# Rework of the sparse path's start-up order, first-tile neighbour list and record-scatter schedule

A Trainium2 kernel in raw Bass, reviewed for correctness before it was run.

## The reference

~~~python
import numpy as np
import jax
import jax.numpy as jnp
def _softmax(x, axis=-1):
    return jax.nn.softmax(x, axis=axis)
def _gelu(x):
    return jax.nn.gelu(x, approximate=True)
def _silu(x):
    return jax.nn.silu(x)
def _sigmoid(x):
    return jax.nn.sigmoid(x)
def _layernorm(x, axis=-1, eps=1e-05):
    m = jnp.mean(x, axis=axis, keepdims=True)
    v = jnp.var(x, axis=axis, keepdims=True)
    return (x - m) / jnp.sqrt(v + eps)
def _scatter_add(tgt, idx, src, axis=0):
    return tgt.at[idx].add(src)
def _segment_sum(src, seg, n):
    return jax.ops.segment_sum(src, seg, n)
kernel_name = 'mk_adj_resnorm_d1_adj_r2_4501f5'
def setup_inputs(seed: int=0):
    np.random.seed(seed)
    _w = jnp.asarray
    def _rec_inputs():
        import jax
        import jax.numpy as jnp
        _gk = jax.random.key(seed)
        x = -9.806e-05 + 1 * jax.random.normal(jax.random.fold_in(_gk, 1), (8192, 128), jnp.float32)
        _w = (1.0 + jnp.arange(8192, dtype=jnp.float32)) ** (-0.5)
        _w = _w / _w.mean()
        _pij = jnp.clip(0.00195312 * _w[:, None] * _w[None, :], 0.0, 1.0)
        _a = jax.random.uniform(jax.random.fold_in(_gk, 2), (8192, 8192)) < _pij
        _af = _a.astype(jnp.float32)
        adj = _af
        return (x, adj)
    x, adj = _rec_inputs()
    def _L0_gnn_setup():
        import jax, jax.numpy as jnp
        import numpy as np
        N, IN, H, C = (2048, 128, 4, 32)
        HC = H * C
        EDGE_P = 0.008
        def _linear_params(key, fan_in, fan_out, bias=True):
            k1, k2 = jax.random.split(key)
            lim = 1.0 / np.sqrt(fan_in)
            W = jax.random.uniform(k1, (fan_in, fan_out), jnp.float32, -lim, lim)
            if not bias:
                return W
            b = jax.random.uniform(k2, (fan_out,), jnp.float32, -lim, lim)
            return (W, b)
        def _transformer_conv(x, adj, Wq, bq, Wk, bk, Wv, bv, Ws, bs, Wb):
            n = x.shape[0]
            q = (x @ Wq + bq).reshape(n, H, C)
            k = (x @ Wk + bk).reshape(n, H, C)
            v = (x @ Wv + bv).reshape(n, H, C)
            attn = jnp.einsum('nhc,mhc->hnm', q, k) / np.float32(np.sqrt(C))
            mask = adj == 0.0
            neg = jnp.where(mask[None], -jnp.inf, attn)
            m = jnp.max(neg, axis=-1, keepdims=True)
            all_inf = jnp.isneginf(m)
            e = jnp.where(mask[None], 0.0, jnp.exp(neg - jnp.where(all_inf, 0.0, m)))
            denom = jnp.sum(e, axis=-1, keepdims=True)
            alpha = e / jnp.where(denom == 0.0, 1.0, denom)
            out = jnp.einsum('hnm,mhc->hnc', alpha, v)
            out = jnp.transpose(out, (1, 2, 0)).reshape(n, C * H)
            x_r = x @ Ws + bs
            beta = jax.nn.sigmoid(jnp.concatenate([out, x_r, out - x_r], axis=-1) @ Wb)
            return beta * x_r + (1.0 - beta) * out
        key = jax.random.key(seed)
        ks = jax.random.split(key, 7)
        x = jax.random.normal(ks[0], (N, IN), jnp.float32)
        adj = (jax.random.uniform(ks[1], (N, N)) < EDGE_P).astype(jnp.float32)
        Wq, bq = _linear_params(ks[2], IN, HC)
        Wk, bk = _linear_params(ks[3], IN, HC)
        Wv, bv = _linear_params(ks[4], IN, HC)
        Ws, bs = _linear_params(ks[5], IN, HC)
        Wb = _linear_params(ks[6], 3 * HC, 1, bias=False)
        return dict(x=x, adj=adj, Wq=Wq, bq=bq, Wk=Wk, bk=bk, Wv=Wv, bv=bv, Ws=Ws, bs=bs, Wb=Wb)
    _L0_gnn_all = _L0_gnn_setup()
    _L0_gnn_in = {k: v for k, v in _L0_gnn_all.items() if k in ('Wq', 'bq', 'Wk', 'bk', 'Wv', 'bv', 'Ws', 'bs', 'Wb')}
    del _L0_gnn_all
    return {'x': x, 'adj': adj, 'L0_gnn_Wq': _L0_gnn_in['Wq'], 'L0_gnn_bq': _L0_gnn_in['bq'], 'L0_gnn_Wk': _L0_gnn_in['Wk'], 'L0_gnn_bk': _L0_gnn_in['bk'], 'L0_gnn_Wv': _L0_gnn_in['Wv'], 'L0_gnn_bv': _L0_gnn_in['bv'], 'L0_gnn_Ws': _L0_gnn_in['Ws'], 'L0_gnn_bs': _L0_gnn_in['bs'], 'L0_gnn_Wb': _L0_gnn_in['Wb']}
def reference(x, adj, L0_gnn_Wq, L0_gnn_bq, L0_gnn_Wk, L0_gnn_bk, L0_gnn_Wv, L0_gnn_bv, L0_gnn_Ws, L0_gnn_bs, L0_gnn_Wb):
    import jax
    import jax.numpy as jnp
    def _L0_gnn_ref(x, adj, Wq, bq, Wk, bk, Wv, bv, Ws, bs, Wb):
        import jax, jax.numpy as jnp
        import numpy as np
        N, IN, H, C = (2048, 128, 4, 32)
        HC = H * C
        EDGE_P = 0.008
        def _linear_params(key, fan_in, fan_out, bias=True):
            k1, k2 = jax.random.split(key)
            lim = 1.0 / np.sqrt(fan_in)
            W = jax.random.uniform(k1, (fan_in, fan_out), jnp.float32, -lim, lim)
            if not bias:
                return W
            b = jax.random.uniform(k2, (fan_out,), jnp.float32, -lim, lim)
            return (W, b)
        def _transformer_conv(x, adj, Wq, bq, Wk, bk, Wv, bv, Ws, bs, Wb):
            n = x.shape[0]
            q = (x @ Wq + bq).reshape(n, H, C)
            k = (x @ Wk + bk).reshape(n, H, C)
            v = (x @ Wv + bv).reshape(n, H, C)
            attn = jnp.einsum('nhc,mhc->hnm', q, k) / np.float32(np.sqrt(C))
            mask = adj == 0.0
            neg = jnp.where(mask[None], -jnp.inf, attn)
            m = jnp.max(neg, axis=-1, keepdims=True)
            all_inf = jnp.isneginf(m)
            e = jnp.where(mask[None], 0.0, jnp.exp(neg - jnp.where(all_inf, 0.0, m)))
            denom = jnp.sum(e, axis=-1, keepdims=True)
            alpha = e / jnp.where(denom == 0.0, 1.0, denom)
            out = jnp.einsum('hnm,mhc->hnc', alpha, v)
            out = jnp.transpose(out, (1, 2, 0)).reshape(n, C * H)
            x_r = x @ Ws + bs
            beta = jax.nn.sigmoid(jnp.concatenate([out, x_r, out - x_r], axis=-1) @ Wb)
            return beta * x_r + (1.0 - beta) * out
        return _transformer_conv(x, adj, Wq, bq, Wk, bk, Wv, bv, Ws, bs, Wb)
    x = _layernorm(x + _L0_gnn_ref(x, adj, L0_gnn_Wq, L0_gnn_bq, L0_gnn_Wk, L0_gnn_bk, L0_gnn_Wv, L0_gnn_bv, L0_gnn_Ws, L0_gnn_bs, L0_gnn_Wb), axis=-1)
    return x
_drawn_inputs = setup_inputs
def setup_inputs(seed=0):
    import zlib
    import numpy as np
    out = dict(_drawn_inputs(seed))
    spreads = {}
    factors = {'L0_gnn_bq': 21.456, 'L0_gnn_bk': 64.0}
    for name, (base, spread) in spreads.items():
        noise = np.random.default_rng([zlib.crc32(name.encode()), seed]).standard_normal(out[name].shape)
        drawn = base * np.exp(spread * noise) if base else spread * noise
        out[name] = jnp.asarray(drawn.astype(out[name].dtype))
    for name, factor in factors.items():
        out[name] = (out[name] * factor).astype(out[name].dtype)
    return out
~~~

## The kernel before

This version passed the check below.

Parts that the change does not touch are left out, as marked.

~~~python
import concourse.bass as bass
from concourse import mybir
from contextlib import ExitStack
F32 = mybir.dt.float32
BF16 = mybir.dt.bfloat16
U32 = mybir.dt.uint32
I32 = mybir.dt.int32
ALU = mybir.AluOpType
ACT = mybir.ActivationFunctionType
AX = mybir.AxisListType.X
P = 128
N = 8192
D = 128
H, C = 4, 32
T = N // P
SCALE = float(C) ** -0.5
EPS = 1e-5
MASKED = -1e30
FLOOR = -1e29
TINY = 1e-30
GROUP = 4
GROUPS = T // GROUP
PARTS = 4
PART = N // PARTS
ADJ_RING = PARTS + 1
SLABS = 16
WORD = N // SLABS
SLABS_A_PART = SLABS // PARTS
LEVELS = 3
CODE = 512
BASE = 127 * CODE
USED = -4.0e7
FIRST_PACK = 7
WINDOWS = [[2, 3], [4, 5, 6, 7]] + [list(range(t, t + 8)) for t in range(8, T, 8)]
WINDOW = 8
SCAN_FROM = WINDOWS[1][0]
LISTED = [0, 74, 61, 57, 49, 42, 40, 38, 34, 35, 34, 28, 33, 30, 28, 28, 28, 27, 26, 23, 23, 23, 24, 22, 22, 24, 23, 21,
          23, 21, 21, 19, 21, 21, 19, 17, 20, 21, 21, 18, 20, 19, 17, 22, 18, 19, 19, 17, 19, 16, 19, 22, 21, 17, 16, 21,
          19, 17, 17, 17, 17, 14, 16, 17]
SLOTS = [0, 74, 61, 39, 49, 31, 27, 23, 35, 25, 23, 21, 19, 17, 16, 14, 28, 19, 17, 15, 14, 13, 12, 10,
         24, 16, 14, 13, 12, 11, 10, 8, 21, 14, 13, 12, 11, 10, 9, 7, 22, 14, 12, 11, 9, 8, 7, 6,
         22, 12, 11, 10, 9, 8, 7, 6, 19, 12, 10, 9, 8, 7, 6, 5]
TOP = 80
MAX_S = 24
RING = 3
RECS = 10
STAGES = 8
REC = 212
LIST_AT = D
NODE_AT = D + TOP
DEGREE_MAX = 1023
GATHER_US = 1.3
SCAN_US = 15.0
LEAD = 4
BEHIND = 4
def chunks(p):
    n = -(-SLOTS[p] // MAX_S)
    return [SLOTS[p] // n + (c < SLOTS[p] % n) for c in range(n)]
def n_chunks(p):
    return len(chunks(p))
UNITS = [(p, c) for p in range(1, T) for c in range(n_chunks(p))]
UNIT_OF = {pc: k for k, pc in enumerate(UNITS)}
SIZES = [chunks(p)[c] for p, c in UNITS]
WINDOW_OF = {t: w for w, tiles in enumerate(WINDOWS) for t in tiles}
def scan_plan():
    at, t, credit = {}, WINDOWS[1][0], 0.0
    for k, (p, c) in enumerate(UNITS):
        credit = min(credit + GATHER_US * (SIZES[k] + (2 if c == 0 else 0)) / SCAN_US, 1.5)
        if credit >= 1 and t < T:
            at[k], t, credit = t, t + 1, credit - 1
    return at
SCAN_AT = scan_plan()
LISTED_AT = {t: k for k, t in SCAN_AT.items()}
KEYS_AT = {LISTED_AT[tiles[-1]]: w for w, tiles in enumerate(WINDOWS) if w > 0}
RANK_AT = {k + 1: w for k, w in KEYS_AT.items()}
PLACE_AT = {k + 2: w for k, w in KEYS_AT.items()}
SCATTER_AT = {min(k + 4, UNIT_OF[WINDOWS[w][0], 0] - 1): w for k, w in KEYS_AT.items()}
def load_plan():
    at = {}
    scattered = {w: k for k, w in SCATTER_AT.items()}
    for p in range(WINDOWS[1][0], T):
        k = max(scattered[WINDOW_OF[p]], UNIT_OF[max(p - LEAD, 1), 0])
        at.setdefault(k, []).append(p)
    return at
LOAD_AT = load_plan()
def multi_upto(p):
    return sum(n_chunks(v) > 1 for v in range(1, p + 1))
def first_slot(p, c):
    return sum(chunks(p)[:c])
def slots_landed(k):
# ... lines 91 to 99 left out
def gnn_resnorm_kernel(nc, x, adj, Wq, bq, Wk, bk, Wv, bv, Ws, bs, Wb, x_cols, out):
    outer = ExitStack()
    with outer:
        kv_dram = nc.dram_tensor("kv_rows", (N, 2 * D), F32, kind="Internal").ap()
        rec_dram = nc.dram_tensor("node_records", (N, REC), F32, kind="Internal").ap()
        def keep(name, shape, dt):
            return outer.enter_context(nc.sbuf_tensor(name, shape, dt))
# ... lines 107 to 120 left out
def sparse_tiles(nc, x, adj, Wq, bq, Wk, bk, Wv, bv, Ws, bs, Wb, kv_dram, x_cols, rec_dram, ident, gate_w, eps_col, tile_list,
                 n_dense, w_all, b_row, bk_col, bq_col, ones, out):
    ctx = ExitStack()
    with ctx:
        def sb(name, shape, dt):
            return ctx.enter_context(nc.sbuf_tensor("s_" + name, shape, dt))
        def bank(name, width=512):
            return ctx.enter_context(nc.psum_tensor("s_" + name, [P, width], F32))
        def sem(name):
            return ctx.enter_context(nc.semaphore("s_" + name))
# ... lines 131 to 269 left out
        POOL_CONSTS = 24 + len(steps) + len(WINDOWS) + (T - 1) + (WINDOW - 1)
        def need(eng, sem, value):
            if value > 0:
                eng.wait_ge(sem, value)
        block = ctx.enter_context(nc.Block())
        @block.sync
        def _(sp):
# ... lines 277 to 282 left out
            for k, w in enumerate((Wq, Ws)):
                sp.dma_start(w_all[:, (2 + k) * D:(3 + k) * D], w).then_inc(weights_in, 16)
            for k, b in enumerate((bq, bs)):
                sp.dma_start(b_row[0:1, (2 + k) * D:(3 + k) * D], b.rearrange("(a c) -> a c", a=1)).then_inc(weights_in, 16)
            sp.dma_start(wb_row[:], Wb.rearrange("c a -> a c")).then_inc(weights_in, 16)
            sp.dma_start(bk_col[:], bk.rearrange("(c a) -> c a", a=1)).then_inc(weights_in, 16)
            sp.dma_start(bq_col[:], bq.rearrange("(c a) -> c a", a=1)).then_inc(weights_in, 16)
            sp.dma_start(rec_in[:, 1, 0:D], x[P:2 * P, :]).then_inc(rec_loaded[1], 16)
            def place_x(w):
                first, n = WINDOWS[w][0], len(WINDOWS[w])
                if w >= 2:
                    sp.wait_ge(scattered[w - 2], 16 * len(WINDOWS[w - 2]))
                sp.dma_start(rec[:, w % 2, 0:n, 0:D], x[first * P:(first + n) * P, :].rearrange("(j p) c -> p j c", p=P)
                             ).then_inc(x_placed[w], 16)
            def load_adj(q):
                t, h = 1 + q // PARTS, q % PARTS
                sp.wait_ge(masked, q - ADJ_RING + 1)
                sp.dma_start(adj_in[:, q % ADJ_RING], adj[t * P:(t + 1) * P, h * PART:(h + 1) * PART]
                             ).then_inc(adj_loaded[q % ADJ_RING], 16)
            def load_record(p):
                sp.wait_ge(scattered[WINDOW_OF[p]], 16 * len(WINDOWS[WINDOW_OF[p]]))
                need(sp, y_stored[p % RECS], 16 * ((p - 1) // RECS))
                sp.dma_start(rec_in[:, p % RECS], rec_dram[p * P:(p + 1) * P, :]).then_inc(rec_loaded[p % RECS], 16)
            for w in range(2):
                place_x(w)
            q = ADJ_RING
            for g in range(GROUPS):
                row = g * GROUP * P
                sp.wait_ge(kv_ready, 2 * (g + 1))
                sp.dma_start(kv_dram[row:row + GROUP * P, :].rearrange("(j p) c -> p j c", p=P),
                             kv_stage[:, g % STAGES]).then_inc(kv_stored[g % STAGES], 16)
                if FIRST_PACK <= g < FIRST_PACK + 2 * PARTS:
                    load_adj(q)
                    q += 1
            while q < PARTS * SCAN_FROM + ADJ_RING:
                load_adj(q)
                q += 1
            for p in WINDOWS[0]:
                load_record(p)
            place_x(2)
            for k in range(len(UNITS)):
                if k in SCATTER_AT and SCATTER_AT[k] + 2 < len(WINDOWS):
                    place_x(SCATTER_AT[k] + 2)
                for p in LOAD_AT.get(k, []):
                    load_record(p)
                if k in SCAN_AT:
                    while q < min(PARTS * (SCAN_AT[k] + 1) + ADJ_RING, PARTS * (T - 1)):
                        load_adj(q)
                        q += 1
            for r in range(RECS):
                sp.wait_ge(y_stored[r], 16 * sum(p % RECS == r for p in range(1, T)))
        @block.gpsimd
        def _(pool):
            nc.gpsimd.memset(ident[:], 0.0).then_inc(consts, 1)
# ... lines 337 to 339 left out
            nc.gpsimd.memset(place_w[:], 1.0).then_inc(consts, 1)
            pool.wait_ge(consts, 5)
            nc.gpsimd.affine_select(out=ident[:], in_=ident[:], compare_op=ALU.not_equal, fill=1.0, base=0,
                                    pattern=[[-1, P]], channel_multiplier=1).then_inc(consts, 1)
            pool.wait_ge(consts, 6)
            nc.gpsimd.iota(words[64:65, :], pattern=[[0, 2], [-1, WORD // 2]], base=WORD // 2 - 1, channel_multiplier=0,
                           allow_small_or_imprecise_dtypes=True).then_inc(consts, 1)
            pool.wait_ge(consts, 7)
            nc.gpsimd.iota(order[:], pattern=[[-1, T]], base=T, channel_multiplier=0,
                           allow_small_or_imprecise_dtypes=True).then_inc(consts, 1)
            pool.wait_ge(consts, 8)
            nc.gpsimd.iota(node_id[:], pattern=[[P, T]], base=0, channel_multiplier=1).then_inc(consts, 1)
            pool.wait_ge(consts, 9)
            nc.gpsimd.iota(node_key[:], pattern=[[-P, T]], base=N - 1, channel_multiplier=-1,
                           allow_small_or_imprecise_dtypes=True).then_inc(consts, 1)
# ... lines 355 to 361 left out
            nc.gpsimd.memset(one_col[:], 1.0).then_inc(consts, 1)
            nc.gpsimd.memset(floor_col[:], float(1 << 24)).then_inc(consts, 1)
            nc.gpsimd.memset(left_over[:, 0:1], 0.0).then_inc(consts, 1)
            nc.gpsimd.memset(not_below[:, 0:1], 0.0).then_inc(consts, 1)
            nc.gpsimd.memset(slot_step[:], 0.0).then_inc(consts, 1)
            nc.gpsimd.memset(rec[:, :, :, D:], 0.0).then_inc(consts, 1)
            for t in range(1, T):
                nc.gpsimd.memset(listed[:, t:t + 1], float(8 * list_rounds(t))).then_inc(consts, 1)
            nc.gpsimd.memset(slot_last[:, 1:2], float(SLOTS[1])).then_inc(consts, 1)
            for tiles in WINDOWS:
                nc.gpsimd.memset(slot_last[:, tiles[0]:tiles[-1] + 1], float(SLOTS[tiles[-1]])).then_inc(consts, 1)
            for k in range(WINDOW - 1):
                nc.gpsimd.memset(rank_edge[:, k:k + 1], float(P * (k + 1))).then_inc(consts, 1)
            pool.wait_ge(consts, 23)
            for tiles, k, step in steps:
                nc.gpsimd.memset(slot_step[:, tiles[0]:tiles[-1] + 1, k:k + 1], float(step)).then_inc(consts, 1)
            pool.wait_ge(consts, POOL_CONSTS)
            last_node = pool.to_reg(N - 1)
            def scatter_records(w):
                pool.wait_ge(x_placed[w], 16)
                pool.wait_ge(spots_ready, w + 1)
                for j, t in enumerate(WINDOWS[w]):
                    nc.gpsimd.indirect_dma_start(
                        out=rec_dram[:, :], out_offset=bass.IndirectOffsetOnAxis(ap=spot[:, t:t + 1], axis=0),
                        in_=rec[:, w % 2, j], in_offset=None,
                        bounds_check=last_node, oob_is_err=False).then_inc(scattered[w], 16)
            def store_rows(p):
                r = p % RECS
                pool.wait_ge(y_ready, p)
                nc.gpsimd.indirect_dma_start(
                    out=out[:, :], out_offset=bass.IndirectOffsetOnAxis(ap=rec_in_u[:, r, NODE_AT:NODE_AT + 1], axis=0),
                    in_=y_out[:, r], in_offset=None,
                    bounds_check=last_node, oob_is_err=False).then_inc(y_stored[r], 16)
            for b in range(STAGES):
                pool.wait_ge(kv_stored[b], 16 * (GROUPS // STAGES))
            pool.wait_ge(first_listed, 1)
            for k, (p, c) in enumerate(UNITS):
                if k == 1:
                    scatter_records(0)
                if k in SCATTER_AT:
                    scatter_records(SCATTER_AT[k])
                if c == 0 and p > 1:
                    pool.wait_ge(rec_loaded[p % RECS], rec_loads(p))
                need(pool, summed, k + 1 - RING)
                for s in range(SIZES[k]):
                    col = LIST_AT + first_slot(p, c) + s
                    nc.gpsimd.indirect_dma_start(
                        out=kv[:, k % RING, s], out_offset=None, in_=kv_dram[:, :],
                        in_offset=bass.IndirectOffsetOnAxis(ap=rec_in_u[:, p % RECS, col:col + 1], axis=0),
                        bounds_check=last_node, oob_is_err=False).then_inc(gathered[k % RING], 16)
                if c == n_chunks(p) - 1 and p > BEHIND:
                    store_rows(p - BEHIND)
            for p in range(T - BEHIND, T):
                store_rows(p)
        @block.tensor
        def _(pe):
            def project_kv(g):
                pe.wait_ge(x_loaded[g // 4], 16)
                for half in range(2):
                    b = 2 * g + half
                    need(pe, kv_ready, b + 1 - 4)
                    for j in range(2):
                        k = g * GROUP + 2 * half + j
                        last = nc.tensor.matmul(ps_kv[b % 4][:, j * 2 * D:(j + 1) * 2 * D], xT[:, k * P:(k + 1) * P],
                                                w_all[:, 0:2 * D], start=True, stop=True)
                    last.then_inc(kv_summed, 1)
            def pack_part(t, h):
                w, k = ps_w[t % 2], part_no(t, h)
                if h == 0:
                    need(pe, words_checked, t - 2)
                    nc.tensor.matmul(w[:], place_w[:], place[:], start=True, stop=False)
                pe.wait_ge(masked, k + 1)
                for s in range(SLABS_A_PART):
                    slab = h * SLABS_A_PART + s
                    last = nc.tensor.matmul(w[:], bit_w[:, SLABS - 1 - slab], mask[:, k % 2, s * WORD:(s + 1) * WORD],
                                            start=False, stop=(slab == SLABS - 1))
                last.then_inc(part_packed, 1)
            def pack_words(t):
                for h in range(PARTS):
                    pack_part(t, h)
            def spread_keys(w):
# ... lines 443 to 445 left out
                for b in range(0, n, 4):
                    m = min(n - b, 4)
                    last = nc.tensor.matmul(ps_key[:, b * P:(b + m) * P], ones_sq[:],
                                            diag[:, b:b + m].rearrange("p a c -> p (a c)"), start=True, stop=True)
                last.then_inc(keys_spread, 1)
            def turn_rows(p):
                pe.wait_ge(rec_loaded[p % RECS], rec_loads(p))
                need(pe, xs_ready, p - 1)
                nc.tensor.transpose(ps_x[:, 0:P], rec_in[:, p % RECS, 0:D], ident[:]).then_inc(rows_turned, 1)
            def project_qr(p):
                pe.wait_ge(xs_ready, p)
                need(pe, q_used, p - 2)
                nc.tensor.matmul(ps_q[p % 2][:, 0:2 * D], ones[:], b_row[0:1, 2 * D:4 * D], start=True, stop=False)
                nc.tensor.matmul(ps_q[p % 2][:, 0:2 * D], xs[:, p % 2], w_all[:, 2 * D:4 * D], start=False,
                                 stop=True).then_inc(q_ready, 1)
            pe.wait_ge(consts, 6)
            pe.wait_ge(kv_weights, 16 * 4)
            nc.tensor.matmul(ps_key[:, 0:2 * D], ones[:], b_row[0:1, 0:2 * D], start=True, stop=True).then_inc(bias_spread, 1)
            pe.wait_ge(places_ready, 1)
            pe.wait_ge(bits_ready, 1)
            for g in range(GROUPS):
                if g == 1:
                    pe.wait_ge(bias_copied, 1)
                project_kv(g)
                k = g - FIRST_PACK
                if 0 <= k < PARTS * 2:
                    pack_part(1 + k // PARTS, k % PARTS)
            pe.wait_ge(kv_ready, 2 * GROUPS)
            pe.wait_ge(gate_summed, 1)
            nc.tensor.matmul(ps_x[:, 0:2 * D], ones[:], gw_row[:], start=True, stop=True).then_inc(gate_spread, 1)
            pack_words(3)
            pe.wait_ge(gate_ready, 1)
            turn_rows(1)
            project_qr(1)
            pe.wait_ge(consts, 12)
            spread_keys(0)
            pack_words(4)
            for k, (p, c) in enumerate(UNITS):
                if c == 0 and p + 1 < T:
                    turn_rows(p + 1)
                scan = k in SCAN_AT and SCAN_AT[k] + 1 < T
                if scan:
                    pack_part(SCAN_AT[k] + 1, 0)
                    pack_part(SCAN_AT[k] + 1, 1)
                if c == 0 and p + 1 < T:
                    project_qr(p + 1)
                if scan:
# ... lines 493 to 495 left out
                for s in range(SIZES[k]):
                    last = nc.tensor.matmul(acc[:, c * D:(c + 1) * D], ident[:], kv[:, k % RING, s, D:2 * D],
                                            start=(s == 0), stop=(s == SIZES[k] - 1))
                last.then_inc(summed, 1)
                if k in RANK_AT:
                    spread_keys(RANK_AT[k])
            pe.wait_ge(over_ready, 1)
            nc.tensor.matmul(ps_x[0:1, 0:T], one_col[:], over[:], start=True, stop=True).then_inc(over_summed, 1)
        @block.scalar
        def _(act):
            act.preload_act_table_set("natural_log_exp_and_others")
            def mask_part(t, h):
                q = part_no(t, h)
                act.wait_ge(adj_loaded[q % ADJ_RING], 16 * (q // ADJ_RING + 1))
                need(act, part_packed, q - 1)
                nc.scalar.activation(mask[:, q % 2], adj_in[:, q % ADJ_RING], ACT.Sign,
                                     accum_out=edges[:, t, h:h + 1]).then_inc(masked, 1)
            def check_words(t):
                act.wait_ge(words_taken, t)
                nc.scalar.activation(word_sign[:], ps_w[t % 2][:], ACT.Sign, bias=floor_col[:],
# ... lines 516 to 519 left out
            def rank_window(w):
                n = len(WINDOWS[w])
                act.wait_ge(keys_spread, w + 1)
                for t in WINDOWS[w]:
                    act.drain()
                    last = nc.scalar.activation(signs[:, 0:n * P], ps_key[:, 0:n * P], ACT.Sign, bias=neg_key[:, t:t + 1],
                                                accum_out=ahead[:, t:t + 1])
                last.then_inc(ranked, 1)
            def copy_xs(p):
                act.wait_ge(rows_turned, p)
                need(act, q_ready, p - 2)
                nc.scalar.copy(xs[:, p % 2], ps_x[:, 0:P]).then_inc(xs_ready, 1)
            def copy_r(p):
                act.wait_ge(q_ready, p)
                nc.scalar.copy(o_r[:, p % RING, D:2 * D], ps_q[p % 2][:, D:2 * D]).then_inc(r_copied, 1)
# ... lines 535 to 537 left out
                nc.scalar.activation(e[p % 2][:, 0:w], sc[:, H:H + w], ACT.Exp, scale=SCALE).then_inc(expd, 1)
            def gate_exp(p):
                r = p % 2
                act.wait_ge(z_ready, p)
                nc.scalar.activation(ez[:, r:r + 1], z[:, r:r + 1], ACT.Exp, scale=-1.0).then_inc(ez_ready, 1)
            def spread_of_y(p):
                r = p % 2
                act.wait_ge(var_ready, p)
                nc.scalar.activation(lnv[:], mv[:, r, 1:2], ACT.Ln, bias=eps_col[:])
                act.drain()
                nc.scalar.activation(rstd[:, r:r + 1], lnv[:], ACT.Exp, scale=-0.5).then_inc(rstd_ready, 1)
            act.wait_ge(x_loaded[0], 16)
            for q in range(ADJ_RING):
                act.dma_start(adj_in[:, q], adj[(1 + q // PARTS) * P:(2 + q // PARTS) * P,
                                                q % PARTS * PART:(q % PARTS + 1) * PART]).then_inc(adj_loaded[q], 16)
            act.wait_ge(consts, 6)
            for s in range(SLABS):
                last = nc.scalar.mul(bit_w[:, s], ident[:], float(CODE << s))
            last.then_inc(bits_ready, 1)
            mask_tile(1)
            act.wait_ge(consts, 19)
            mask_tile(2)
            check_words(1)
            mask_tile(3)
            check_words(2)
            copy_xs(1)
            copy_r(1)
            check_words(3)
            rank_window(0)
            mask_tile(4)
            for k, (p, c) in enumerate(UNITS):
                t = SCAN_AT.get(k, T)
                scan = t + 1 < T
                if scan:
                    mask_part(t + 1, 0)
                    mask_part(t + 1, 1)
                if c == 0 and p + 1 < T:
                    copy_xs(p + 1)
                exp_chunk(k)
# ... lines 577 to 597 left out
        def _(dve):
            def score_chunk(k):
# ... lines 600 to 622 left out
                nc.vector.tensor_tensor(sc_sh, sc_sh, peak[:, r, c].unsqueeze(1).to_broadcast([P, s, H]),
                                        ALU.subtract).then_inc(shifted, 1)
            def weigh_chunk(k):
                p, c = UNITS[k]
# ... lines 627 to 629 left out
                e_sh = e[r][:, 0:s * H].rearrange("p (s h) -> p s h", h=H)
                nc.vector.tensor_tensor(v, v, e_sh.unsqueeze(3).to_broadcast([P, s, H, C]), ALU.mult).then_inc(weighted, 1)
                last = nc.vector.tensor_reduce(dens[:, r, c], e[r][:, 0:s * H].rearrange("p (s h) -> p h s", h=H), AX,
                                               ALU.add)
                if c == n_chunks(p) - 1:
                    last.then_inc(q_used, 1)
            def take_words(t):
                w = ps_w[t % 2]
                dve.wait_ge(part_packed, part_no(t, PARTS - 1) + 1)
                nc.vector.max(wtop[:, 0:8], w[:])
                dve.drain()
                for k in range(1, list_rounds(t)):
                    last = nc.vector.match_replace(words[:], wtop[:, 8 * k - 8:8 * k], w[:] if k == 1 else words[:], USED)
                    if k == 1:
                        last.then_inc(words_taken, 1)
                    dve.drain()
                    nc.vector.max(wtop[:, 8 * k:8 * k + 8], words[:])
                    dve.drain()
            def list_edges(t):
# ... lines 649 to 666 left out
                dve.drain()
                nc.vector.tensor_scalar(whigh[:, 0:n], wlev[:, LEVELS - 1, 0:n].bitcast(I32), 0x7F800000, None,
                                        ALU.bitwise_and)
                all_cand = cand[:, 0:LEVELS * n]
                nc.vector.scalar_tensor_tensor(out=all_cand.rearrange("p (l n) -> p l n", l=LEVELS), in0=wexp[:, :, 0:n],
                                               scalar=float(CODE),
                                               in1=wpos[:, 0:n].unsqueeze(1).to_broadcast([P, LEVELS, n]),
                                               op0=ALU.mult, op1=ALU.add)
                dve.drain()
                nc.vector.tensor_tensor_reduce(out=spare[:, 0:n], in0=wlev[:, LEVELS - 1, 0:n], in1=whigh[:, 0:n].bitcast(F32),
                                               scale=1.0, scalar=0.0, op0=ALU.subtract, op1=ALU.max,
                                               accum_out=left_over[:, t:t + 1])
                for k in range(rounds):
                    nc.vector.max(top[:, 8 * k:8 * k + 8], all_cand)
                    dve.drain()
                    if k + 1 < rounds:
                        nc.vector.match_replace(all_cand, top[:, 8 * k:8 * k + 8], all_cand, 0.0)
                        dve.drain()
                if t > 1 and w >= 2 and t == WINDOWS[w][0]:
                    dve.wait_ge(scattered[w - 2], 16 * len(WINDOWS[w - 2]))
                m = min(n, width)
                if m < width:
                    nc.vector.memset(slot[:, LIST_AT + m:LIST_AT + width], float(N))
                last = nc.vector.tensor_scalar(slot[:, LIST_AT:LIST_AT + m], top[:, 0:m], -1.0, float(BASE + N - 1),
                                               ALU.mult, ALU.add)
                if t == 1:
                    nc.vector.tensor_copy(slot[:, NODE_AT:NODE_AT + 1], node_id[:, 1:2])
                    last.then_inc(first_listed, 1)
                nc.vector.tensor_scalar(spare[:, 0:n], top[:, 0:n], float(BASE), 0.0, ALU.is_lt, ALU.add,
                                        accum_out=unused[:, t:t + 1])
            def make_keys(w):
                tiles, n = slice(WINDOWS[w][0], WINDOWS[w][-1] + 1), len(WINDOWS[w])
                dve.drain()
                nc.vector.tensor_reduce(degree[:, tiles], edges[:, tiles], AX, ALU.add)
                dve.drain()
                nc.vector.tensor_scalar(key[:, tiles], degree[:, tiles], float(DEGREE_MAX), float(N), ALU.min, ALU.mult)
                dve.drain()
                nc.vector.tensor_tensor(key[:, tiles], key[:, tiles], node_key[:, tiles], ALU.add)
                dve.drain()
                nc.vector.tensor_scalar(neg_key[:, tiles], key[:, tiles], -1.0, None, ALU.mult)
                nc.vector.tensor_tensor(diag[:, 0:n], ident[:].unsqueeze(1).to_broadcast([P, n, P]),
                                        key[:, tiles].unsqueeze(2).to_broadcast([P, n, P]),
                                        ALU.mult).then_inc(diag_ready, 1)
            def find_spots(w):
                first, n = WINDOWS[w][0], len(WINDOWS[w])
# ... lines 712 to 717 left out
            def join_chunks(p):
# ... lines 719 to 722 left out
                nc.vector.tensor_tensor(below[:, r, 0:n], peak[:, r, 0:n], mtop[:].unsqueeze(1).to_broadcast([P, n, H]),
                                        ALU.subtract).then_inc(below_ready, 1)
            def attend(p):
                r, o, n = p % 2, p % RING, n_chunks(p)
                sums, total = acc[:, 0:D], dens[:, r, 0]
                dve.drain()
                dve.wait_ge(summed, UNIT_OF[p, n - 1] + 1)
                if n > 1:
                    dve.wait_ge(share_ready, multi_upto(p))
# ... lines 732 to 750 left out
                nc.vector.tensor_tensor_reduce(out=junk[:], in0=o_r[:, o], in1=gate_w[:], scale=1.0, scalar=0.0,
                                               op0=ALU.mult, op1=ALU.add, accum_out=z[:, r:r + 1]).then_inc(z_ready, 1)
                nc.vector.tensor_tensor(diff[:], o_r[:, o, D:2 * D], o_r[:, o, 0:D], ALU.subtract)
                nc.vector.tensor_tensor(base[:], rec_in[:, p % RECS, 0:D], o_r[:, o, 0:D], ALU.add)
# ... lines 755 to 767 left out
            def normalize(p):
# ... lines 769 to 771 left out
                nc.vector.tensor_scalar(y_out[:, p % RECS], y[:], mv[:, r, 0:1], rstd[:, r:r + 1], ALU.subtract,
                                        ALU.mult).then_inc(y_ready, 1)
            dve.wait_ge(consts, 7)
            nc.vector.memset(place[0:1, :], -float(1 << 24))
# ... lines 776 to 778 left out
            def add_kv_bias(g):
                need(dve, kv_stored[g % STAGES], 16 * (g // STAGES))
                for half in range(2):
                    b = 2 * g + half
                    dve.wait_ge(kv_summed, b + 1)
                    nc.vector.tensor_tensor(kv_stage[:, g % STAGES, 2 * half:2 * half + 2],
                                            ps_kv[b % 4].rearrange("p (j c) -> p j c", j=2),
                                            b_kv[:].unsqueeze(1).to_broadcast([P, 2, 2 * D]), ALU.add).then_inc(kv_ready, 1)
            dve.wait_ge(bias_spread, 1)
            nc.vector.tensor_copy(b_kv[:], ps_key[:, 0:2 * D]).then_inc(bias_copied, 1)
            dve.drain()
            for g in range(GROUPS):
                add_kv_bias(g)
                if g == FIRST_PACK + PARTS + 1:
                    take_words(1)
                if g == FIRST_PACK + PARTS + 3:
                    dve.wait_ge(consts, POOL_CONSTS)
                    list_edges(1)
            dve.wait_ge(weights_in, 16 * 7)
            nc.vector.tensor_tensor(gw_row[0:1, 0:D], wb_row[0:1, 0:D], wb_row[0:1, 2 * D:3 * D], ALU.add)
            nc.vector.tensor_tensor(gw_row[0:1, D:2 * D], wb_row[0:1, D:2 * D], wb_row[0:1, 2 * D:3 * D],
                                    ALU.subtract).then_inc(gate_summed, 1)
            take_words(2)
            list_edges(2)
            dve.wait_ge(gate_spread, 1)
            nc.vector.tensor_copy(gate_w[:], ps_x[:, 0:2 * D]).then_inc(gate_ready, 1)
            take_words(3)
            list_edges(3)
            make_keys(0)
            find_spots(0)
            for k, (p, c) in enumerate(UNITS):
                score_chunk(k)
                if c == 0 and p > 1:
                    attend(p - 1)
                if k in SCAN_AT:
                    take_words(SCAN_AT[k])
                weigh_chunk(k)
                if c == 0 and p > 1:
# ... lines 817 to 865 left out
def dense_tiles(nc, x, adj, kv_dram, x_cols, ident, gate_w, eps_col, tile_list, n_dense, w_all, b_row, bk_col, bq_col, ones,
                out):
    SW = 1024
    SG = N // SW
    EW = 2048
    TW = 512
    TG = N // TW
    ctx = ExitStack()
    with ctx:
        def sb(name, shape, dt):
            return ctx.enter_context(nc.sbuf_tensor(name, shape, dt))
        def ps(name, shape, dt):
            return ctx.enter_context(nc.psum_tensor(name, shape, dt))
        def sem(name):
            return ctx.enter_context(nc.semaphore("d_" + name))
# ... lines 881 to 946 left out
        def _(sp):
            sp.dma_start(kT[:], x_cols).then_inc(xT_in, 16)
            n = count(sp)
            with sp.Fori(0, n) as i:
                tile = sp.value_load(tile_list[0:1, bass.ds(i, 1)], min_val=0, max_val=T - 1)
                row = sp.snap(tile * P)
                sp.wait_ge(pen_ready, i)
                sp.dma_start(adj_in[:], adj[bass.ds(row, P), :]).then_inc(adj_loaded, 16)
                sp.wait_ge(y_ready, i)
                sp.dma_start(x_in[:], x[bass.ds(row, P), :]).then_inc(rows_loaded, 16)
# ... lines 957 to 961 left out
        def _(pe):
# ... lines 963 to 970 left out
            with pe.Fori(0, n) as i:
# ... lines 972 to 979 left out
                def scores(h):
                    for g in range(SG):
                        pe.wait_ge(masked, H * SG * i + (h * SG + g - 1)) if h * SG + g >= 2 else None
                        for k in range(SW // 512):
                            col = g * SW + k * 512
                            last = nc.tensor.matmul(ps_s[g % 2][:, k * 512:(k + 1) * 512], qT[h * C:(h + 1) * C, :],
                                                    kT[h * C:(h + 1) * C, col:col + 512], start=True, stop=True)
                        last.then_inc(scored, 1)
                scores(0)
                for h in range(H):
# ... lines 990 to 993 left out
                    for g in range(TG + 1):
                        step = TG * (H * i + h) + g
                        if g < TG:
                            pe.wait_ge(expd, (N // EW) * (H * i + h) + g * TW // EW + 1)
                            for k in range(TW // P):
                                col = g * TW + k * P
                                last = nc.tensor.transpose(ps_w[g % 2][:, k * P:(k + 1) * P],
                                                           sc[:, h % 2, col:col + P], ident[:])
                            last.then_inc(turned, 1)
                        if g > 0:
                            pe.wait_ge(wT_ready, step)
                            for k in range(TW // P):
                                b = (g - 1) * (TW // P) + k
                                last = nc.tensor.matmul(ps_o[:, h * C:(h + 1) * C],
                                                        wT[:, (g - 1) % 2, k * P:(k + 1) * P],
                                                        v_rows[:, b, h * C:(h + 1) * C], start=(b == 0),
                                                        stop=(b == T - 1))
                            last.then_inc(summed, 1)
                pe.wait_ge(z_ready, i + 1)
                pe.sem_inc(turn, 1)
        @block.scalar
        def _(act):
            act.preload_act_table_set("natural_log_exp_and_others")
            act.wait_ge(adj_loaded, 16)
            act.dma_start(v_rows[:], kv_dram[:, D:2 * D].rearrange("(b p) c -> p b c", p=P)).then_inc(v_in, 16)
            for g in range(N // 512):
# ... lines 1020 to 1049 left out
        def _(dve):
            n = count(dve)
            with dve.Fori(0, n) as i:
                dve.wait_ge(adj_loaded, 16 * i + 16)
                nc.vector.tensor_scalar(pen[:], adj_in[:], 0.0, MASKED, ALU.is_equal, ALU.mult).then_inc(pen_ready, 1)
                dve.drain()
                for h in range(H):
                    for g in range(SG):
# ... lines 1058 to 1060 left out
                        nc.vector.tensor_tensor_reduce(
                            out=sc[:, h % 2, g * SW:(g + 1) * SW], in0=ps_s[g % 2][:], in1=pen[:, g * SW:(g + 1) * SW],
                            scale=1.0, scalar=FLOOR, op0=ALU.add, op1=ALU.max,
                            accum_out=gmax[:, h, g:g + 1]).then_inc(masked, 1)
                    dve.drain()
                    nc.vector.tensor_reduce(z[:], gmax[:, h], AX, ALU.max)
                    dve.drain()
                    nc.vector.tensor_scalar(shift[:, h:h + 1], z[:], -SCALE, None, ALU.mult).then_inc(shift_ready, 1)
                dve.wait_ge(expd, (N // EW) * H * (i + 1))
                nc.vector.tensor_reduce(den[:], dsum[:], AX, ALU.add)
# ... lines 1071 to 1102 left out
_INS = ['x', 'adj', 'L0_gnn_Wq', 'L0_gnn_bq', 'L0_gnn_Wk', 'L0_gnn_bk', 'L0_gnn_Wv', 'L0_gnn_bv', 'L0_gnn_Ws',
        'L0_gnn_bs', 'L0_gnn_Wb']
def kernel(**inputs):
# ... lines 1106 to 1111 left out
    for name in _INS:
        a = _np.ascontiguousarray(inputs[name])
        arrays[f"in_{name}"] = a
        args.append(nc.dram_tensor(f"in_{name}", a.shape, _mybir.dt.from_np(a.dtype), kind="ExternalInput").ap())
    cols = _np.ascontiguousarray(inputs['x'].T)
    arrays["in_x_cols"] = cols
    args.append(nc.dram_tensor("in_x_cols", cols.shape, _mybir.dt.from_np(cols.dtype), kind="ExternalInput").ap())
    args.append(nc.dram_tensor("out_rows", (8192, 128), _mybir.dt.float32, kind="ExternalOutput").ap())
# ... lines 1120 to 1123 left out
~~~

## The change

The change lets the first gathers start sooner. Tile 1's neighbour list is written in four pieces as the top-8 rounds produce them, and the gather queue waits for only the piece it needs. Start-up work is reordered: one adjacency tile is loaded early, the gate weights are spread sooner, and tile 1's query projection comes before tiles 2 and 3 are packed. Record scatters follow a new plan that runs them at most six units after their window's keys and no later than their consumers allow, with window 0 at unit 2.

~~~diff
--- before.py
+++ after.py
@@ -29,9 +29,9 @@
 LEVELS = 3
 CODE = 512
 BASE = 127 * CODE
 USED = -4.0e7
-FIRST_PACK = 7
+FIRST_PACK = 9
 WINDOWS = [[2, 3], [4, 5, 6, 7]] + [list(range(t, t + 8)) for t in range(8, T, 8)]
 WINDOW = 8
 SCAN_FROM = WINDOWS[1][0]
 LISTED = [0, 74, 61, 57, 49, 42, 40, 38, 34, 35, 34, 28, 33, 30, 28, 28, 28, 27, 26, 23, 23, 23, 24, 22, 22, 24, 23, 21,
@@ -73,9 +73,17 @@
 LISTED_AT = {t: k for k, t in SCAN_AT.items()}
 KEYS_AT = {LISTED_AT[tiles[-1]]: w for w, tiles in enumerate(WINDOWS) if w > 0}
 RANK_AT = {k + 1: w for k, w in KEYS_AT.items()}
 PLACE_AT = {k + 2: w for k, w in KEYS_AT.items()}
-SCATTER_AT = {min(k + 4, UNIT_OF[WINDOWS[w][0], 0] - 1): w for k, w in KEYS_AT.items()}
+def scatter_plan():
+    at = {2: 0}
+    for k, w in KEYS_AT.items():
+        last = UNIT_OF[WINDOWS[w][0] - 1, 0] - (w > 1)
+        if w + 2 < len(WINDOWS):
+            last = min(last, LISTED_AT[WINDOWS[w + 2][0]] - 1)
+        at[min(k + 6, last)] = w
+    return at
+SCATTER_AT = scatter_plan()
 def load_plan():
     at = {}
     scattered = {w: k for k, w in SCATTER_AT.items()}
     for p in range(WINDOWS[1][0], T):
@@ -295,34 +303,31 @@
                 sp.dma_start(rec[:, w % 2, 0:n, 0:D], x[first * P:(first + n) * P, :].rearrange("(j p) c -> p j c", p=P)
                              ).then_inc(x_placed[w], 16)
             def load_adj(q):
                 t, h = 1 + q // PARTS, q % PARTS
-                sp.wait_ge(masked, q - ADJ_RING + 1)
+                need(sp, masked, q - ADJ_RING + 1)
                 sp.dma_start(adj_in[:, q % ADJ_RING], adj[t * P:(t + 1) * P, h * PART:(h + 1) * PART]
                              ).then_inc(adj_loaded[q % ADJ_RING], 16)
             def load_record(p):
                 sp.wait_ge(scattered[WINDOW_OF[p]], 16 * len(WINDOWS[WINDOW_OF[p]]))
                 need(sp, y_stored[p % RECS], 16 * ((p - 1) // RECS))
                 sp.dma_start(rec_in[:, p % RECS], rec_dram[p * P:(p + 1) * P, :]).then_inc(rec_loaded[p % RECS], 16)
             for w in range(2):
                 place_x(w)
-            q = ADJ_RING
+            q = PARTS
             for g in range(GROUPS):
                 row = g * GROUP * P
                 sp.wait_ge(kv_ready, 2 * (g + 1))
                 sp.dma_start(kv_dram[row:row + GROUP * P, :].rearrange("(j p) c -> p j c", p=P),
                              kv_stage[:, g % STAGES]).then_inc(kv_stored[g % STAGES], 16)
-                if FIRST_PACK <= g < FIRST_PACK + 2 * PARTS:
-                    load_adj(q)
-                    q += 1
             while q < PARTS * SCAN_FROM + ADJ_RING:
                 load_adj(q)
                 q += 1
             for p in WINDOWS[0]:
                 load_record(p)
             place_x(2)
             for k in range(len(UNITS)):
-                if k in SCATTER_AT and SCATTER_AT[k] + 2 < len(WINDOWS):
+                if k in SCATTER_AT and 2 < SCATTER_AT[k] + 2 < len(WINDOWS):
                     place_x(SCATTER_AT[k] + 2)
                 for p in LOAD_AT.get(k, []):
                     load_record(p)
                 if k in SCAN_AT:
@@ -393,14 +398,13 @@
                     in_=y_out[:, r], in_offset=None,
                     bounds_check=last_node, oob_is_err=False).then_inc(y_stored[r], 16)
             for b in range(STAGES):
                 pool.wait_ge(kv_stored[b], 16 * (GROUPS // STAGES))
-            pool.wait_ge(first_listed, 1)
             for k, (p, c) in enumerate(UNITS):
-                if k == 1:
-                    scatter_records(0)
                 if k in SCATTER_AT:
                     scatter_records(SCATTER_AT[k])
+                if p == 1:
+                    pool.wait_ge(first_listed, c + 1)
                 if c == 0 and p > 1:
                     pool.wait_ge(rec_loaded[p % RECS], rec_loads(p))
                 need(pool, summed, k + 1 - RING)
                 for s in range(SIZES[k]):
@@ -467,17 +471,18 @@
                 if g == 1:
                     pe.wait_ge(bias_copied, 1)
                 project_kv(g)
                 k = g - FIRST_PACK
-                if 0 <= k < PARTS * 2:
-                    pack_part(1 + k // PARTS, k % PARTS)
-            pe.wait_ge(kv_ready, 2 * GROUPS)
+                if 0 <= k < PARTS:
+                    pack_part(1, k)
             pe.wait_ge(gate_summed, 1)
             nc.tensor.matmul(ps_x[:, 0:2 * D], ones[:], gw_row[:], start=True, stop=True).then_inc(gate_spread, 1)
-            pack_words(3)
             pe.wait_ge(gate_ready, 1)
             turn_rows(1)
+            pe.wait_ge(kv_ready, 2 * GROUPS)
             project_qr(1)
+            pack_words(2)
+            pack_words(3)
             pe.wait_ge(consts, 12)
             spread_keys(0)
             pack_words(4)
             for k, (p, c) in enumerate(UNITS):
@@ -546,23 +551,23 @@
                 nc.scalar.activation(lnv[:], mv[:, r, 1:2], ACT.Ln, bias=eps_col[:])
                 act.drain()
                 nc.scalar.activation(rstd[:, r:r + 1], lnv[:], ACT.Exp, scale=-0.5).then_inc(rstd_ready, 1)
             act.wait_ge(x_loaded[0], 16)
-            for q in range(ADJ_RING):
-                act.dma_start(adj_in[:, q], adj[(1 + q // PARTS) * P:(2 + q // PARTS) * P,
-                                                q % PARTS * PART:(q % PARTS + 1) * PART]).then_inc(adj_loaded[q], 16)
+            for q in range(PARTS):
+                act.dma_start(adj_in[:, q], adj[P:2 * P, q * PART:(q + 1) * PART]).then_inc(adj_loaded[q], 16)
             act.wait_ge(consts, 6)
             for s in range(SLABS):
                 last = nc.scalar.mul(bit_w[:, s], ident[:], float(CODE << s))
             last.then_inc(bits_ready, 1)
             mask_tile(1)
             act.wait_ge(consts, 19)
+            copy_xs(1)
+            copy_r(1)
+            check_words(1)
             mask_tile(2)
-            check_words(1)
             mask_tile(3)
             check_words(2)
-            copy_xs(1)
-            copy_r(1)
+            act.drain()
             check_words(3)
             rank_window(0)
             mask_tile(4)
             for k, (p, c) in enumerate(UNITS):
@@ -675,24 +680,30 @@
                 dve.drain()
                 nc.vector.tensor_tensor_reduce(out=spare[:, 0:n], in0=wlev[:, LEVELS - 1, 0:n], in1=whigh[:, 0:n].bitcast(F32),
                                                scale=1.0, scalar=0.0, op0=ALU.subtract, op1=ALU.max,
                                                accum_out=left_over[:, t:t + 1])
+                def write_rows(first, end):
+                    return nc.vector.tensor_scalar(slot[:, LIST_AT + first:LIST_AT + end], top[:, first:end], -1.0,
+                                            float(BASE + N - 1), ALU.mult, ALU.add)
+                done = 0
+                if t == 1:
+                    nc.vector.tensor_copy(slot[:, NODE_AT:NODE_AT + 1], node_id[:, 1:2])
                 for k in range(rounds):
                     nc.vector.max(top[:, 8 * k:8 * k + 8], all_cand)
                     dve.drain()
+                    if t == 1 and done < n_chunks(1) and first_slot(1, done + 1) <= 8 * k + 8:
+                        write_rows(first_slot(1, done), first_slot(1, done + 1)).then_inc(first_listed, 1)
+                        done += 1
                     if k + 1 < rounds:
                         nc.vector.match_replace(all_cand, top[:, 8 * k:8 * k + 8], all_cand, 0.0)
                         dve.drain()
                 if t > 1 and w >= 2 and t == WINDOWS[w][0]:
                     dve.wait_ge(scattered[w - 2], 16 * len(WINDOWS[w - 2]))
                 m = min(n, width)
                 if m < width:
                     nc.vector.memset(slot[:, LIST_AT + m:LIST_AT + width], float(N))
-                last = nc.vector.tensor_scalar(slot[:, LIST_AT:LIST_AT + m], top[:, 0:m], -1.0, float(BASE + N - 1),
-                                               ALU.mult, ALU.add)
-                if t == 1:
-                    nc.vector.tensor_copy(slot[:, NODE_AT:NODE_AT + 1], node_id[:, 1:2])
-                    last.then_inc(first_listed, 1)
+                if t > 1:
+                    write_rows(0, m)
                 nc.vector.tensor_scalar(spare[:, 0:n], top[:, 0:n], float(BASE), 0.0, ALU.is_lt, ALU.add,
                                         accum_out=unused[:, t:t + 1])
             def make_keys(w):
                 tiles, n = slice(WINDOWS[w][0], WINDOWS[w][-1] + 1), len(WINDOWS[w])
@@ -788,21 +799,20 @@
             nc.vector.tensor_copy(b_kv[:], ps_key[:, 0:2 * D]).then_inc(bias_copied, 1)
             dve.drain()
             for g in range(GROUPS):
                 add_kv_bias(g)
-                if g == FIRST_PACK + PARTS + 1:
-                    take_words(1)
-                if g == FIRST_PACK + PARTS + 3:
-                    dve.wait_ge(consts, POOL_CONSTS)
-                    list_edges(1)
-            dve.wait_ge(weights_in, 16 * 7)
-            nc.vector.tensor_tensor(gw_row[0:1, 0:D], wb_row[0:1, 0:D], wb_row[0:1, 2 * D:3 * D], ALU.add)
-            nc.vector.tensor_tensor(gw_row[0:1, D:2 * D], wb_row[0:1, D:2 * D], wb_row[0:1, 2 * D:3 * D],
-                                    ALU.subtract).then_inc(gate_summed, 1)
+                if g == 8:
+                    dve.wait_ge(weights_in, 16 * 7)
+                    nc.vector.tensor_tensor(gw_row[0:1, 0:D], wb_row[0:1, 0:D], wb_row[0:1, 2 * D:3 * D], ALU.add)
+                    nc.vector.tensor_tensor(gw_row[0:1, D:2 * D], wb_row[0:1, D:2 * D], wb_row[0:1, 2 * D:3 * D],
+                                            ALU.subtract).then_inc(gate_summed, 1)
+            take_words(1)
+            dve.wait_ge(gate_spread, 1)
+            nc.vector.tensor_copy(gate_w[:], ps_x[:, 0:2 * D]).then_inc(gate_ready, 1)
+            dve.wait_ge(consts, POOL_CONSTS)
+            list_edges(1)
             take_words(2)
             list_edges(2)
-            dve.wait_ge(gate_spread, 1)
-            nc.vector.tensor_copy(gate_w[:], ps_x[:, 0:2 * D]).then_inc(gate_ready, 1)
             take_words(3)
             list_edges(3)
             make_keys(0)
             find_spots(0)
~~~

## The check

The check is the build for the chip, then a run in the instruction-level simulator with its race detector on. The run must end, and the outputs must be finite and agree with the reference within bounds. The ways it can end:

A. it passes
B. a data race: two accesses to the same memory (SBUF, PSUM or DRAM) that nothing orders, a PSUM bank conflict among them
C. a semaphore race: a wait that different increments can meet, or an increment or clear that is not ordered with a wait and can change what the wait sees
D. deadlock or hang: instructions wait on each other for ever, whether the build finds the cycle, the simulator stops, or the run times out
E. NaN or inf turns up in an output or on the way
F. wrong values: finite, but they differ from the reference by more than the check allows
G. a read of memory that was never written or still holds another tile's data, or an access out of bounds
H. the build refuses the kernel: no space, an operand or instruction that the hardware rules do not allow, or a check of the builder such as low-precision accumulation
I. the chip stops the program with an error

## The review, before the run

**Scatter plan.**
- Chunk counts give units 0–3 for p=1, 4–6 for p=2, 7–8 for p=3, and k=p+12 from p=17. `SCAN_AT` is t=k+4 up to k=58, then 63 at k=60.
- `KEYS_AT` falls at 3, 11, 19, 27, 35, 43, 51, 60. `scatter_plan` then gives {2:0, 7:1, 15:2, 25:3, 33:4, 41:5, 49:6, 57:7, 66:8}, with no key collision.
- Spots come from `PLACE_AT` at 5, 13, 21, … 62, always before the scatter unit.
- DVE's `dve.wait_ge(scattered[w - 2], ...)` sits at units 4, 12, 20, 28, 36, 44, 52. The matching scatters are at 2, 7, 15, 25, 33, 41, 49, all earlier.

**Window 0 at unit 2.**
- PE blocks at unit 0 in `turn_rows(2)` until record 2 is loaded, so nothing is summed yet.
- Pool's `need(pool, summed, k + 1 - RING)` is non-positive for units 0–2, and the scatter comes before it. `spots_ready` 1 comes from DVE's prelude, which needs no gather. No cycle.

**Record loads.**
- `turn_rows(4)` runs at PE unit 7, and pool scatters window 1 before unit 7's gather. Later windows are at least one unit ahead: record 16 is wanted at PE unit 26 and scattered at 25.
- `y_stored` waits hold: record 18 loads at SP step 25 and needs `store_rows(8)`, issued at unit 23. Record 58 loads at step 66 and needs `store_rows(48)`, issued at unit 64.
- SP blocks at step 25 in `place_x(5)`. It has already issued adjacency parts below 121, and ACT needs only 116–119 at unit 25.
- `place_x(2)` runs once, because `2 < SCATTER_AT[k] + 2` skips window 0.

**Adjacency ring.**
- ACT loads parts 0–3 and SP continues at q=4 into the unused slot 4. `need` drops the zero wait.
- Part q reuses slot q%5 after `masked` ≥ q-4. The counts 16*(q//5+1) still match.

**Prelude order.**
- PE packs tile 1 at g=9–12, using ACT's own loads.
- DVE raises `gate_summed` at g=8, after all seven `weights_in` DMAs.
- PE's gate matmul leads to DVE's `gate_w` copy, then `turn_rows(1)`, `copy_xs(1)`, `project_qr(1)` and `copy_r(1)`.
- ACT then runs `check_words(1)` and masks tiles 2 and 3, while PE packs them. `pack_words(3)` needs `words_checked` 1, already given. `pack_words(4)` needs 2, given before `rank_window(0)`. No cycle.
- `word_sign` is rewritten by adjacent checks 2 and 3, and the new `act.drain()` orders them. Checks 1 and 2 are ordered through PE's packing.

**Tile 1's list.**
- The chunks are 19, 19, 18, 18, with ends 19, 38, 56, 74. They are reached after rounds k=2, 4, 6, 9 of ten, one per round.
- That makes four `first_listed` increments against waits of `c + 1`, up to 4.
- Each `write_rows` follows the drain after its `max`, so `top` is final there. Later rounds write only later columns, and the values match the old single write.
- Pool's index reads and DVE's later writes touch different columns of `rec_in`. The node column is copied before the first piece, after `consts` is complete.
- `slot` is used with no definition in the visible part below line 666, so it must come from the omitted lines above. The new closure can see it.

**Least trusted place.**
- `pe.wait_ge(kv_ready, 2 * GROUPS)` now stands after the gate matmul and `turn_rows(1)`, both of which write `ps_x`. If `ps_kv` borrowed `ps_x`'s bank, PE would write while DVE still reads K/V sums.
- The allocation is not shown. The uses suggest `ps_w` 2, `ps_key` 2 (1024 columns), `ps_q` 2, `ps_x` 1 and `acc` 1, which fills eight banks, so `ps_kv` must alias something.
- The `bias_copied` wait at g=1 points to `ps_key` for two of its banks. The wait placed just before `project_qr(1)` points to `ps_q` for the others. `spread_keys(0)` also comes after it. This is inferred, not proved.

**Numerics.** The arithmetic and operand order of the results are unchanged.

Chances: A 83%, B 7%, C 2%, D 4%, E 0.5%, F 1%, G 1%, H 1%, I 0.5%.

Forecast: A.

## The result

The version passed the check. It also gave the right result on a Trainium2 chip.

## An earlier try

An earlier version of this change deadlocked:

~~~text
DeadlockException: Deadlock detected!
simulate(): machine quiescent with 8 timeline(s) still parked — deadlock:
  core 0 I-1172: parked on SemWait { wait: SyncWait { sync_type: semaphore, id: 160, ant_name: Some("s_rec_loaded4"), wait_mode: sem_ge_imm, wait_value: Some(16), wait_reg: None }, receive_overhead_ns: 8 }
  core 0 I-202: parked on SemWait { wait: SyncWait { sync_type: semaphore, id: 130, ant_name: Some("s_masked"), wait_mode: sem_ge_imm, wait_value: Some(47), wait_reg: None }, receive_overhead_ns: 0 }
  core 0 I-2904: parked on SemWait { wait: SyncWait { sync_type: semaphore, id: 160, ant_name: Some("s_rec_loaded4"), wait_mode: sem_ge_imm, wait_value: Some(16), wait_reg: None }, receive_overhead_ns: 12 }
  core 0 I-5723: parked on SemWait { wait: SyncWait { sync_type: semaphore, id: 169, ant_name: Some("s_rows_turned"), wait_mode: sem_ge_imm, wait_value: Some(4), wait_reg: None }, receive_overhead_ns: 4 }
  core 0 I-8420: parked on SemWait { wait: SyncWait { sync_type: semaphore, id: 175, ant_name: Some("s_expd"), wait_mode: sem_ge_imm, wait_value: Some(8), wait_reg: None }, receive_overhead_ns: 7 }
[cut]
~~~

From that version to this one:

~~~diff
--- before.py
+++ after.py
@@ -71,19 +71,19 @@
     return at
 SCAN_AT = scan_plan()
 LISTED_AT = {t: k for k, t in SCAN_AT.items()}
 KEYS_AT = {LISTED_AT[tiles[-1]]: w for w, tiles in enumerate(WINDOWS) if w > 0}
 RANK_AT = {k + 1: w for k, w in KEYS_AT.items()}
 PLACE_AT = {k + 2: w for k, w in KEYS_AT.items()}
 def scatter_plan():
     at = {2: 0}
     for k, w in KEYS_AT.items():
-        last = UNIT_OF[WINDOWS[w][0], 0] - (1 if w == 1 else 2)
+        last = UNIT_OF[WINDOWS[w][0] - 1, 0] - (w > 1)
         if w + 2 < len(WINDOWS):
             last = min(last, LISTED_AT[WINDOWS[w + 2][0]] - 1)
         at[min(k + 6, last)] = w
     return at
 SCATTER_AT = scatter_plan()
 def load_plan():
     at = {}
     scattered = {w: k for k, w in SCATTER_AT.items()}
     for p in range(WINDOWS[1][0], T):
~~~

## Which parts matter

Each of these was run through the same check:

- the change without its part at lines 314 to 403 (from `if FIRST_PACK <= g < FIRST_PACK + 2 * PARTS:`) of the kernel before: failed with a data race ("RaceCondition: Single-core race (core 0) / WRITE(node_records) without proper synchronization with prior op READ(node_records) that updates s_rec_loaded2 to 16, but this WRITE only waited on s_rec_loaded2 >= 0. Both are SDMA packets (numbered per (queue, engine) ring, over the whole run, in the order their producers registered them): prior is packets on HWDGE queue of SP (qSPDynamicHW) engines 0,1,2,3,4,5,6,7,8,9,10,11,12,13,14,15 (#51 on engine 0); current is packet #40 on SWDGE queue 0 (qPoolDynamic) engine 0: different DMA queues, and nothing but a wa")
- the change without its part at lines 471 to 552 (from `if 0 <= k < PARTS * 2:`) of the kernel before: deadlocked ("DeadlockException: Deadlock detected! / simulate(): machine quiescent with 19 timeline(s) still parked — deadlock: /   core 0 I-2502: parked on DeviceAcquire { device: Engine { engine: PE, component: WAIT_STAGE }, role: OTHER, parts: DeviceParts { mask: 65535, mode: 0 } }")
- the change without its part at lines 682 to 804 (from `if k + 1 < rounds:`) of the kernel before: deadlocked ("DeadlockException: Deadlock detected! / simulate(): machine quiescent with 10 timeline(s) still parked — deadlock: /   core 0 I-112: parked on SemWait { wait: SyncWait { sync_type: semaphore, id: 130, ant_name: Some("s_masked"), wait_mode: sem_ge_imm, wait_value: Some(5), wait_reg: None }, receive_overhead_ns: 0 }")

## Why

Four couplings between engines are tested here, by an earlier try and three runs with a part left out.

**Window 1's scatter step.**
- Tile 3 has two chunks (units 7–8) and tile 4 starts at unit 9. The final `last = UNIT_OF[WINDOWS[w][0] - 1, 0] - (w > 1)` puts window 1 at 7. The earlier expression gave 9 − 1 = 8.
- For every later window the tile before its first has one chunk, so both expressions agree. That single entry separates deadlock from pass.
- `load_plan` puts `load_record(4)` at the scatter's step, so in the earlier try at SP step 8. SP step 7 came before it and was to load adjacency parts 49–52. Part 51 needs `masked` ≥ 47, the printed wait.
- ACT at unit 7 had masked parts 44 and 45, a count of 46. It then stood at `copy_xs(p + 1)`, waiting for `rows_turned` ≥ 4, as printed.
- PE at unit 7 begins with `turn_rows(4)`, which waits for `rec_loaded[4]`. The record comes only from SP step 8. So SP waited for ACT, ACT for PE, and PE for a load later in SP's own order.
- DVE's `expd` ≥ 8 fits, since unit 7's exponential never ran.
- At step 7 SP now issues `load_record(4)` ahead of that step's `load_adj` calls. Part 48, the last one before, needs only `masked` ≥ 44, which ACT finishes at unit 6.

**Window 0 scattered once.** The plan now holds `{2: 0}`, and the pool loop drops `if k == 1`. The run that kept the old pool and SP lines scattered window 0 at unit 1 and again at unit 2. The second write met SP's read of record 2, the reported race on `node_records`. Those old lines also call `place_x(2)` twice and wait only for `first_listed` ≥ 1. Whether either would fail by itself was not run.

**Tile 2 packed after all K/V groups.** SP now loads parts from 4 on after its `kv_ready` loop, and ACT runs `copy_xs(1)` before `mask_tile(2)`. The run without the part at lines 471 to 552 kept the old PE order and ACT's five loads, but had ACT's new order after them. PE at g=13 then runs `pack_part(2, 0)`, which needs `masked` ≥ 5, ahead of `turn_rows(1)`. ACT has masked four parts and waits in `copy_xs(1)` for `turn_rows(1)`. This cycle is read from the code. The printed line shows only the tensor engine's wait stage parked.

**Gate weights before tile 2's words.** PE waits for `gate_ready` before `pack_words(2)`, so DVE must copy `gate_w` before `take_words(2)`. With the old DVE part, `take_words(2)` came first and each waited on the other. ACT then stood at `copy_xs(1)` with four parts masked. SP's load of part 9 needs five, which fits the printed `masked` ≥ 5. The old condition `g == FIRST_PACK + PARTS + 3` would also be 16, which `range(GROUPS)`, 0 to 15, never reaches, so tile 1 would never be listed.

**List pieces.** Chunks of 19, 19, 18 and 18 end at 19, 38, 56 and 74. They are written after rounds 2, 4, 6 and 9 of ten, giving four increments for `c + 1` up to 4. `top` is final there because `dve.drain()` follows each `max`.

**Not settled.** No run isolates the `c + 1` wait, the new `act.drain()` before `check_words(3)`, the guard on `place_x`, or the moved `kv_ready` wait. Slips in these were not run. The bank that `ps_kv` shares is in left-out lines. No timing gain is shown.

## On a chip

The result reports that this version also gave the right result on a Trainium2 chip, so the values are confirmed beyond the simulator for what was run there. The chip run by itself does not prove the orders: the Trainium skill's "PSUM — Partial Sum Buffer" says the hardware does not arbitrate when two engines meet in one bank and quadrant, and the allocation behind `ps_kv` is not shown. How often the chip run was repeated is not shown either.

## The review in hindsight

The forecast was right. The deciding step was computing the plan with real numbers, `{2:0, 7:1, 15:2, 25:3, ...}`, and setting it beside PE's use: "`turn_rows(4)` runs at PE unit 7, and pool scatters window 1 before unit 7's gather." That is the entry whose value 8 deadlocked in the earlier try. The prelude order also agrees with the two runs with a part left out that deadlocked. No run tests the counts for the list pieces by themselves.

There is one real gap. For window 1 the review stopped at the pool's scatter and did not follow the record through SP. Pool issuing the scatter in time is not enough: `load_record(4)` must also come before the adjacency loads that need a `masked` count ACT reaches only after `copy_xs(4)`, the first of which is part 51. In the earlier try pool could reach its scatter at unit 8, and the kernel still hung on SP's order.

The review made this SP-against-ACT comparison only at step 25 ("adjacency parts below 121"). Step 7, where the scatter has no unit to spare, needed it most: parts below 49 issued, 44–47 needed. The conclusion holds there too, but the review did not show it.

It gave its least trust to the moved `kv_ready` wait and said that its view of the banks was inferred. No run tests that place alone.

## What to carry to other kernels

When a schedule table moves a step later, follow the data through every in-order queue to its consumer, including the loads that share the queue and wait on something else. Here one entry moved from 8 to 7 decided between deadlock and pass, because an adjacency load stood ahead of a record load. Work out the first windows' entries with real numbers: here the earlier expression's own exception for window 1 gave 8, where 7 passes. When an action moves into a table or a start-up order changes, check that the old call is gone and that every engine's order moved with it.
